# A change to a kernel

A Trainium2 kernel in raw Bass. Each change is traced through the code before it is run; then its result is given, and at the end why.

## The inputs

The reference program's inputs, by name, type and shape:

~~~text
x: float32 [2, 256, 128]
ctx_1024: float32 [2, 512, 128]
mask_BxS2_bf1: bool [2, 512]
mask_BxS2_bk0: bool [2, 512]
L0_attn_Wq: float32 [128, 128]
L0_attn_Aq: float32 [128, 8]
L0_attn_Bq: float32 [8, 128]
L0_attn_Wk: float32 [128, 128]
L0_attn_Ak: float32 [128, 8]
L0_attn_Bk: float32 [8, 128]
L0_attn_Wv: float32 [128, 128]
L0_attn_Av: float32 [128, 8]
L0_attn_Bv: float32 [8, 128]
L0_attn_Wp: float32 [128, 128]
L0_xattn_ln1_s: float32 [128]
L0_xattn_ln1_b: float32 [128]
L0_xattn_lnc_s: float32 [128]
L0_xattn_lnc_b: float32 [128]
L0_xattn_Wq: float32 [128, 1024]
L0_xattn_Wkv: float32 [128, 2048]
L0_xattn_null_kv: float32 [2, 64]
L0_xattn_Wo: float32 [1024, 128]
L0_xattn_lno_s: float32 [128]
L0_xattn_lno_b: float32 [128]
L0_ffn_gate_w: float32 [8, 128]
L0_ffn_balance_bias: float32 [8]
L0_ffn_w1: float32 [8, 256, 128]
L0_ffn_w2: float32 [8, 128, 256]
L1_attn_Wq: float32 [128, 128]
L1_attn_bq: float32 [128]
L1_attn_Wk: float32 [128, 128]
L1_attn_bk: float32 [128]
L1_attn_Wv: float32 [128, 128]
L1_attn_bv: float32 [128]
L1_attn_Wo: float32 [128, 128]
L1_attn_bo: float32 [128]
L1_xattn_Wq: float32 [128, 128]
L1_xattn_bq: float32 [128]
L1_xattn_Wk: float32 [128, 128]
L1_xattn_bk: float32 [128]
L1_xattn_Wv: float32 [128, 128]
L1_xattn_bv: float32 [128]
L1_xattn_Wo: float32 [128, 128]
L1_xattn_bo: float32 [128]
L1_ffn_gate_w: float32 [64, 128]
L1_ffn_gate_b: float32 [64]
L1_ffn_w1: float32 [64, 88, 128]
L1_ffn_w2: float32 [64, 128, 88]
L1_ffn_w3: float32 [64, 88, 128]
L1_ffn_ws1: float32 [176, 128]
L1_ffn_ws2: float32 [128, 176]
L1_ffn_ws3: float32 [176, 128]
~~~

## The kernel

This version passes the check below. Parts that the changes do not touch are left out, as marked.

~~~python
from contextlib import ExitStack
import numpy as np
import concourse.bass as bass
from concourse import mybir
P = 128
B, T, S2 = 2, 256, 512
N = B * T
NT = N // P
H = 16
DH = P // H
XC = 8
XD = 64
E0, F0, K0 = 8, 256, 2
E1, F1, K1, CAP = 64, 88, 6, 64
W = 64
PAD = T + W
EPS_POST, EPS_X = 1e-5, 1e-6
BIG = 1e30
BLK = 384
F32, F16, BF16, U8 = mybir.dt.float32, mybir.dt.float16, mybir.dt.bfloat16, mybir.dt.uint8
ALU = mybir.AluOpType
ACT = mybir.ActivationFunctionType
AX = mybir.AxisListType.X
ds = bass.ds
COLS = ["ln1_s", "ln1_b", "lnc_s", "lnc_b", "a1_bq", "a1_bk", "a1_bv", "x1_bq", "x1_bk", "x1_bv"]
ROWS = ["lno_s", "lno_b", "a1_bo", "x1_bo"]
C_ID, C_HM, C_SL, C_REL, C_WIN, C_NH, C_HALF, C_LT = 0, 128, 144, 160, 544, 1056, 1312, 1314
C_ALL = C_LT + E0 * E0
G_CUM, G_ONE, G_ID, G_SLOT = 0, 128, 640, 768
G_ALL = G_SLOT + E1 * CAP
V_UP, PR_UP = 64.0, 2048.0
# ... lines 32 to 47 left out
    g = np.zeros((P, G_ALL), np.float16)
    g[:, G_CUM:G_CUM + P] = p[:, None] <= j[None]
    g[:, G_ONE:G_ONE + 512] = 1
    g[:, G_ID:G_ID + P] = np.eye(P)
    g[:, G_SLOT:G_SLOT + E1 * CAP] = np.arange(E1 * CAP)[None] // E1 + 1
    return c, g
def decoder(nc, x, ctx, mask_x0, mask_x1, consts, halfs, cols, rows, gate_rows, lora, w_a0, w_x0, wo_x0, null_kv,
            gate0, w_e0, w_a1, w_x1, gate1, w13_e1, w2_e1, ws13, ws2, out):
    with ExitStack() as stack:
        def sb(name, shape, dt=F32):
            return stack.enter_context(nc.sbuf_tensor(name, shape, dt))
        def sem(name):
            return stack.enter_context(nc.semaphore(name))
        ps = stack.enter_context(nc.psum_tensor("ps", [P, 8, 512], F32))
        PT_BANK, O_BANK, Y_BANK = 4, 6, 7
# ... lines 63 to 74 left out
        nkv = sb("nkv", [P, 2])
        wo_all = sb("wo_all", [P, H, P])
# ... lines 77 to 81 left out
        RING = 4
# ... lines 83 to 86 left out
        X = sb("X", [P, NT, P])
        XB = sb("XB", [P, NT, P])
        R = sb("R", [P, NT, P])
        XT = sb("XT", [P, N])
        XN = sb("XN", [P, NT, P])
        XTP = sb("XTP", [P, B, PAD])
        C = sb("C", [P, 8, P])
        CN = sb("CN", [P, 8, P])
        CNT = sb("CNT", [P, B * S2])
        CT = sb("CT", [P, N])
        QT = sb("QT", [P, N])
        KT = sb("KT", [P, B * PAD])
        V = sb("V", [P, 8, P])
        OT = sb("OT", [P, N])
        Kh = sb("Kh", [P, 2, B * PAD])
        VM = P + 16
        Vh = sb("Vh", [P, 2, 8, VM])
        region = sb("region", [P, 8192])
        def part_of(buffer, first, **sizes):
            names = " ".join(sizes)
            width = int(np.prod(list(sizes.values())))
            return buffer[:, first:first + width].rearrange(f"p ({names}) -> p {names}", **sizes)
        NS = part_of(region, 0, i=2, c=1024)
        PR = part_of(region, 2048, i=2, c=1024)
        PTS = part_of(region, 4096, i=2, c=1024)
        NM = sb("NM", [P, 2, 4])
        MN = sb("MN", [P, 2, 4])
        RS = sb("RS", [P, 2, 4])
        RI = sb("RI", [P, 2, 4])
# ... lines 116 to 120 left out
        ve = sb("ve", [P, 4])
        rstd = sb("rstd", [P, 4])
        negpad = sb("negpad", [P, B, S2])
        negrel = sb("negrel", [P, B, BLK])
        zh = sb("zh", [P, P], F16)
        region2 = sb("region2", [P, 5120])
        QC = part_of(region2, 0, i=2, c=N)
        KC = part_of(region2, 1024, i=2, c=B * S2)
        VC = region2[:, 3072:5120].bitcast(F16).rearrange("p (i t h two d) -> p i t h two d", i=2, t=8, h=2, two=2)
        PRH, PRL = (region[:, 6144 + 1024 * k:7168 + 1024 * k].bitcast(F16).rearrange("p (i c) -> p i c", i=2)
                    for k in range(2))
        PTH, PTL = (region[:, 4096 + 1024 * k:5120 + 1024 * k].bitcast(F16).rearrange("p (i c) -> p i c", i=2)
                    for k in range(2))
        PT16 = ps[:, PT_BANK:PT_BANK + 2, :].bitcast(F16)
        OC = sb("OC", [P, 2, 2, N])
        nk2 = sb("nk2", [P, 2])
        nv16 = part_of(region, 6144, a=H, b=H)
        nvo = sb("nvo", [H, P])
        SN = sb("SN", [P, 2, NT, 2])
        DN = sb("DN", [P, 2, 2])
        PN = sb("PN", [P, 2, 2])
        TS = sb("TS", [P, 2, 2])
        PNN = sb("PNN", [P, NT, H])
        PNT = sb("PNT", [H, N])
        Z0 = sb("Z0", [P, NT, E0])
# ... lines 146 to 157 left out
        MC = sb("MC", [P, B])
        MVB = sb("MVB", [P, B])
# ... lines 160 to 163 left out
        MX = sb("MX", [P, NT])
        NMX = sb("NMX", [P, NT])
        SX = sb("SX", [P, NT])
        EX = part_of(CNf, 0, t=NT, e=E1)
        SC = part_of(CNf, 256, t=NT, e=E1)
        SB = part_of(CNf, 512, t=NT, e=E1)
        T8 = sb("T8", [P, NT, 8])
        GTM = part_of(CNf, 768, t=NT, e=E1)
        EQM = part_of(npf, 0, t=NT, e=E1)
        LEAD = E1 // 2
        SCAN = sb("SCAN", [P, 2, NT, LEAD + E1])
        ROOM = sb("ROOM", [P, NT])
        SEL = part_of(npf, 256, t=NT, e=E1)
        SELh = sb("SELh", [P, NT, E1], F16)
        WT = part_of(npf, 512, t=NT, e=E1)
        XH = sb("XH", [P, NT, P], F16)
        XL = sb("XL", [P, NT, P], F16)
        QS = sb("QS", [P, NT, E1], F16)
        PH = region[:].bitcast(F16).rearrange("p (t s e) -> p t s e", t=NT, s=CAP)
        XBT = part_of(region2, 0, e=E1, s=CAP)
        e0f = e0w[:].rearrange("p e k f -> p (e k f)")
        ZG = part_of(e0f[0:F1, :], 0, k=2, n=N)
        ZH = part_of(e0f[0:F1, :], 1024, k=2, n=N)
        PM = part_of(e0f, 2048, i=2, n=N)
        GG = sb("GG", [F1, 2, 2 * CAP])
        HG = sb("HG", [F1, 2, 2 * CAP])
        PW = sb("PW", [P, 2, NT, 2 * CAP])
        YS = sb("YS", [P, 2, P])
# ... lines 192 to 211 left out
        turned = sem("turned")
# ... lines 213 to 286 left out
        SEL_DONE = 19
        LAST = 3
        def run_steps(eng, steps, step, before=4, unroll=2):
            for t in range(before):
                step(t, t % 2)
            with eng.Fori(before // unroll, steps // unroll) as i:
                for k in range(unroll):
                    step(unroll * i + k, k % 2)
            for t in range(steps, steps + LAST):
                step(t, t % 2)
        def run_pairs(eng, pair):
            for t in range(RING):
                pair(t, t)
            with eng.Fori(1, PAIRS // RING) as i:
                for r in range(RING):
                    pair(RING * i + r, r)
            for t in range(PAIRS, PAIRS + 2):
                pair(t, t % RING)
        def known(t):
            return isinstance(t, int)
# ... lines 307 to 315 left out
        pads = sem("pads")
# ... lines 317 to 345 left out
        PAIRS = E1 // 2
        block = stack.enter_context(nc.Block())
        @block.sync
        def _(sp):
            sp.dma_start(X[:], x.rearrange("(t p) d -> p t d", p=P)).then_inc(ld.x, 16)
            sp.dma_start(cs[:], consts).then_inc(ld.consts, 16)
            sp.dma_start(lora_sb[:], lora).then_inc(ld.lora, 16)
            sp.dma_start(wa0[:], w_a0).then_inc(ld.w_a0, 16)
            sp.dma_start(C[:], ctx.rearrange("(t p) d -> p t d", p=P)).then_inc(ld.ctx, 16)
            sp.dma_start(vec[:], cols).then_inc(ld.vectors, 16)
            sp.dma_start(row[:], rows.broadcast_to([P, len(ROWS), P])).then_inc(ld.vectors, 16)
            sp.dma_start(grow[:], gate_rows.broadcast_to([P, E0 + E1])).then_inc(ld.vectors, 16)
            sp.dma_start(mask_words[:, 0], mask_x0.broadcast_to([P, B, S2 // 4])).then_inc(ld.mask, 16)
            sp.dma_start(mask_words[:, 1], mask_x1.broadcast_to([P, B, S2 // 4])).then_inc(ld.mask, 16)
            sp.dma_start(hs[:], halfs).then_inc(ld.halfs, 16)
            sp.dma_start(wo_all[:], wo_x0).then_inc(ld.wo_all, 16)
            sp.dma_start(g0w[:], gate0).then_inc(ld.gate0, 16)
            sp.dma_start(e0w[:], w_e0).then_inc(ld.w_e0, 16)
            sp.dma_start(wa1[:], w_a1).then_inc(ld.w_a1, 16)
            sp.dma_start(wx1[:], w_x1).then_inc(ld.late, 16)
            sp.dma_start(g1w[:], gate1).then_inc(ld.late, 16)
            sp.dma_start(ws13_sb[:], ws13).then_inc(ld.late, 16)
            sp.dma_start(ws2_sb[:], ws2).then_inc(ld.late, 16)
            sp.dma_start(nkv[:], null_kv).then_inc(ld.nkv, 16)
            sp.dma_start(x0ring[:, 0], w_x0[0]).then_inc(x0.w_even, 16)
            sp.dma_start(x0ring[:, 1], w_x0[1]).then_inc(x0.w_odd, 16)
            with sp.Fori(1, XC // 2) as i:
                for k, arrived in ((0, x0.w_even), (1, x0.w_odd)):
                    sp.wait_ge(x0.v_ps, 2 * i + k - 1)
                    sp.dma_start(x0ring[:, k], w_x0[ds(2 * i + k, 1)].rearrange("a p k d -> (a p) k d")).then_inc(arrived, 16)
            ring_full = (e1.w0, e1.w1, e1.w2, e1.w3)
            for r in range(RING):
# ... lines 378 to 390 left out
        def _(pool):
            nc.gpsimd.memset(zero[:], 0.0)
            nc.gpsimd.memset(mhalf[:], -0.5)
            nc.gpsimd.memset(zcol[:], 0.0)
            nc.gpsimd.memset(zh[:], 0.0)
            nc.gpsimd.memset(mean_col[:], 1.0 / S2)
            nc.gpsimd.memset(SCAN[:], 0.0)
            nc.gpsimd.memset(Vh[:], 0.0)
            nc.gpsimd.memset(XTP[:], 0.0).then_inc(const_ready, 1)
            pool.wait_ge(ld.consts, 16)
            def root(n):
                pool.wait_ge(const_ready, 1)
                pool.wait_ge(ln_var, n + 1)
                nc.gpsimd.tensor_tensor(rstd[:], ve[:], mhalf[:], ALU.pow).then_inc(ln_rstd, 1)
            def masked_heads(s):
                window = s.kind == "window"
                width = B * PAD if window else N
                tiles = 8 if window else NT
                pool.wait_ge(s.k_out, 1)
                pool.wait_ge(s.act_out, 2)
                pool.wait_ge(const_ready, 1)
                def step(t, p):
                    if not known(t) or t < H:
                        if not known(t) or t >= 2:
                            pool.wait_ge(s.scores, t - 1)
                            pool.wait_ge(const_ready, 1)
                        nc.gpsimd.tensor_tensor(Kh[:, p, 0:width], KT[:, 0:width],
                                                cs[:, ds(t + C_HM, 1)].broadcast_to([P, width]),
                                                ALU.mult).then_inc(s.kh_ready, 1)
                    if not known(t) or t >= 2:
                        if not known(t) or t >= 4:
                            pool.wait_ge(s.heads, t - 3)
                            pool.wait_ge(const_ready, 1)
                        nc.gpsimd.tensor_copy(Vh[:, p, 0:tiles, ds(8 * t - 16, 8)],
                                              zero[:, 0:8 * tiles].rearrange("p (t d) -> p t d", t=tiles)
# ... lines 426 to 428 left out
                        nc.gpsimd.tensor_copy(Vh[:, p, 0:tiles, ds(8 * t, 8)],
                                              V[:, 0:tiles, ds(8 * t - 16, 8)]).then_inc(s.vh_ready, 1)
                for t in range(4):
                    step(t, t % 2)
# ... lines 433 to 437 left out
                for p in range(2):
                    pool.wait_ge(s.heads, H)
                    nc.gpsimd.tensor_copy(Vh[:, p, 0:tiles, 8 * (H + p):8 * (H + p) + 8],
                                          zero[:, 0:8 * tiles].rearrange("p (t d) -> p t d", t=tiles)
                                          ).then_inc(s.pool_chain, 1)
                pool.wait_ge(s.pool_chain, H + 2)
            root(0)
            root(1)
            masked_heads(a0)
            root(2)
            pool.wait_ge(ln_done, 3)
            pool.wait_ge(ld.vectors, 48)
            nc.gpsimd.tensor_tensor(XB[:], X[:], row[:, 1, :].unsqueeze(1).broadcast_to([P, NT, P]),
                                    ALU.add).then_inc(x0.base, 1)
            root(3)
            root(4)
            root(5)
            root(6)
            nc.gpsimd.memset(KT[:].rearrange("p (b k) -> p b k", b=B)[:, :, 0:W], 0.0).then_inc(pads, 1)
            pool.wait_ge(pads, 1)
            pool.wait_ge(ln_done, 7)
            nc.gpsimd.tensor_tensor(XB[:], X[:], row[:, 2, :].unsqueeze(1).broadcast_to([P, NT, P]),
                                    ALU.add).then_inc(a1.bias_added, 1)
            masked_heads(a1)
            root(7)
            pool.wait_ge(ln_done, 8)
            nc.gpsimd.tensor_tensor(XB[:], X[:], row[:, 3, :].unsqueeze(1).broadcast_to([P, NT, P]),
                                    ALU.add).then_inc(x1.bias_added, 1)
# ... lines 466 to 469 left out
        def _(pe):
            def turn(n, k, bank=Y_BANK):
                for t in range(NT):
                    last = nc.tensor.transpose(ps[:, bank, t * P:(t + 1) * P], k[:, t, :], ident)
                last.then_inc(turned, 1)
            def head_steps(s):
                window = s.kind == "window"
# ... lines 477 to 536 left out
            def out_proj(s, w):
                pe.wait_ge(s.act_out, 3)
                for t in range(NT):
                    last = nc.tensor.matmul(ps[:, Y_BANK, t * P:(t + 1) * P], OT[:, t * P:(t + 1) * P], w[:, 3, :],
                                            start=True, stop=True)
                last.then_inc(s.proj, 1)
# ... lines 543 to 551 left out
            pe.wait_ge(turned_out, 1)
            nc.tensor.matmul(ps[:, 1, :], wa0[:, 0, :], XT[:], start=True, stop=True).then_inc(a0.proj, 1)
            nc.tensor.matmul(ps[:, 2, :], wa0[:, 1, :], XT[:], start=True, stop=True).then_inc(a0.proj, 1)
            for t in range(NT):
                last = nc.tensor.matmul(ps[:, 3, t * P:(t + 1) * P], XT[:, t * P:(t + 1) * P], wa0[:, 2, :],
# ... lines 557 to 559 left out
            pe.wait_ge(a0.k_out, 1)
            pe.wait_ge(ld.halfs, 16)
            pe.wait_ge(const_ready, 1)
            head_steps(a0)
            out_proj(a0, wa0)
            for k, src in enumerate((CN[:, 0:4], CN[:, 4:8], None)):
# ... lines 566 to 568 left out
                else:
                    pe.wait_ge(ld.ctx, 16)
                    for t in range(NT):
                        last = nc.tensor.transpose(ps[:, 2, t * P:(t + 1) * P], C[:, 4 * (t // 2) + t % 2, :], ident)
                    last.then_inc(turned, 1)
            pe.wait_ge(x0.null_w, 1)
            pe.wait_ge(ld.wo_all, 16)
            for h in range(H):
                last = nc.tensor.matmul(ps[0:H, 3, 0:P], nv16[:, h, :], wo_all[:, h, :],
                                        start=(h == 0), stop=(h == H - 1))
            last.then_inc(x0.nvo_ps, 1)
            def project_q(c, p):
                pe.wait_ge(x0.w_odd if p else x0.w_even, 16 * (c // 2 + 1) if known(c) else (c - p) * 8 + 16)
                nc.tensor.matmul(ps[:, 0, :], x0ring[:, p, 0, :], XT[:], start=True, stop=True).then_inc(x0.q_ps, 1)
            def project_k(c, p):
                for b in range(B):
                    last = nc.tensor.matmul(ps[:, 2 + b, :], x0ring[:, p, 1, :], CNT[:, b * S2:(b + 1) * S2],
                                            start=True, stop=True)
                last.then_inc(x0.k_ps, 1)
            def project_v(c, p):
                for t in range(8):
                    last = nc.tensor.matmul(ps[:, t // 4, (t % 4) * P:(t % 4 + 1) * P], CNT[:, t * P:(t + 1) * P],
                                            x0ring[:, p, 2, :], start=True, stop=True)
                last.then_inc(x0.v_ps, 1)
            def null_scores(c, p):
                pe.wait_ge(x0.q, c + 1)
                for t in range(NT):
                    last = nc.tensor.matmul(ps[:, 2, 2 * t:2 * t + 2], QC[:, p, t * P:(t + 1) * P], nk2[:],
                                            start=True, stop=True)
                last.then_inc(x0.sn_ps, 1)
            def out_chunk(c, p):
                for k in range(2):
                    for t in range(NT):
                        nc.tensor.matmul(ps[:, Y_BANK, t * P:(t + 1) * P], OC[:, p, k, t * P:(t + 1) * P],
                                         wo_all[:, ds(2 * c + k, 1), :].rearrange("p a d -> p (a d)"),
                                         start=False, stop=False, skip_group_check=True)
            def unit(c, cp, j, last_chunk=False):
                u, p = 4 * c + j, j % 2
                if not known(u) or u < 4 * XC:
                    if j == 0:
                        pe.wait_ge(x0.v, c + 1)
                        pe.wait_ge(x0.v_low, c + 1)
                    elif j == 1:
                        pe.wait_ge(x0.sn, c + 1)
                    elif last_chunk:
                        pe.wait_ge(x0.neg, u - 1)
                    else:
                        pe.wait_ge(x0.k if j == 3 else x0.q, c + 2)
                    b, r = j // 2, XD * p
                    for k in range(2):
                        last = nc.tensor.matmul(ps[:, 2 * p + k, :], QC[r:r + XD, cp, b * T + k * P:b * T + (k + 1) * P],
                                                KC[r:r + XD, cp, b * S2:(b + 1) * S2], start=True, stop=True)
                    last.then_inc(x0.scores, 1)
                    if j == 3 and not last_chunk:
                        pe.wait_ge(x0.neg, 4 * c + 3)
                        project_v(c + 1, 1 - cp)
                if not known(u) or 2 <= u < 4 * XC + 2:
                    for part, (src, ready, used) in enumerate(((PRH, x0.high, x0.flip_act), (PRL, x0.probs, x0.flip_dve))):
                        pe.wait_ge(ready, u - 1)
                        if not known(u) or u >= 3:
                            pe.wait_ge(used, u - 2)
                        for kt in range(4):
                            for k in range(2):
                                last = nc.tensor.transpose(PT16[:, part, kt * T + k * P:kt * T + (k + 1) * P],
                                                           src[:, p, k * S2 + kt * P:k * S2 + (kt + 1) * P], ident16)
                        last.then_inc(x0.flipped, 1)
                if (not known(u) or u >= 3) and (j < 3 or not known(c) or c < XC):
                    vp, w = (cp, 0) if j == 3 else (1 - cp, j + 1)
                    b, h = w // 2, w % 2
                    if not known(u) or u >= 4:
                        pe.wait_ge(x0.oc, u - 3)
                    for part, (src, ready) in enumerate(((PTH, x0.flip_act), (PTL, x0.flip_dve))):
                        pe.wait_ge(ready, u - 2)
                        for kt in range(4):
                            last = nc.tensor.matmul(ps[:, O_BANK, 0:T],
                                                    VC[:, vp, 4 * b + kt, h].rearrange("p two d -> p (two d)"),
                                                    src[:, 1 - p, kt * T:(kt + 1) * T],
                                                    start=(kt == 0 and part == 0), stop=(kt == 3 and part == 1))
                    last.then_inc(x0.heads, 1)
                if j == 0 and (not known(c) or c >= 2):
                    pe.wait_ge(x0.oc, 4 * c - 4)
                    out_chunk(c - 2, cp)
                if not known(u) or u < 4 * XC:
                    if j == 1 and not last_chunk:
                        pe.wait_ge(x0.neg, 4 * c + 1)
                        project_q(c + 1, 1 - cp)
                        pe.wait_ge(x0.neg, 4 * c + 2)
                        project_k(c + 1, 1 - cp)
                    if j == 3 and not last_chunk:
                        pe.wait_ge(x0.neg, 4 * c + 4)
                        null_scores(c + 1, 1 - cp)
            pe.wait_ge(ln_done, 4)
            pe.wait_ge(a0.resid, 1)
            turn(3, XN)
            pe.wait_ge(turned_out, 5)
            project_q(0, 0)
            project_k(0, 0)
            pe.wait_ge(x0.q, 1)
            project_v(0, 0)
            pe.wait_ge(x0.k, 1)
            null_scores(0, 0)
            nc.tensor.matmul(ps[:, Y_BANK, :], zh[:], hs[:, G_ONE:G_ONE + 512], start=True, stop=False,
                             skip_group_check=True)
            for j in range(8):
                unit(j // 4, j // 4, j % 4)
            with pe.Fori(1, XC // 2 - 1) as i:
                for j in range(8):
# ... lines 676 to 678 left out
            for j in range(3):
                unit(XC, 0, j)
            pe.wait_ge(x0.oc, 4 * XC)
            out_chunk(XC - 1, 1)
            pe.wait_ge(x0.probs, 4 * XC)
            for t in range(NT):
                last = nc.tensor.transpose(ps[0:H, 0, t * P:(t + 1) * P], PNN[:, t, :], ident)
            last.then_inc(x0.pnt_ps, 1)
            pe.wait_ge(x0.pnt, 1)
            pe.wait_ge(x0.nvo, 1)
            for t in range(NT):
                last = nc.tensor.matmul(ps[:, Y_BANK, t * P:(t + 1) * P], PNT[:, t * P:(t + 1) * P], nvo[:],
# ... lines 691 to 701 left out
            def hidden(e):
                for k in range(2):
                    if e >= 2:
                        pe.wait_ge(e0.silu, 2 * (e - 2) + k + 1)
                    nc.tensor.matmul(ps[:, 2 * (e % 2) + k, :], e0w[:, e, 0, k * P:(k + 1) * P], XT[:],
                                     start=True, stop=True).then_inc(e0.hidden, 1)
# ... lines 708 to 832 left out
        def _(act):
            nc.scalar.preload_act_table(ACT.Exp)
            def head_steps(s):
                window = s.kind == "window"
                def step(t, p):
# ... lines 838 to 851 left out
                    if not known(t) or 2 <= t < H + 2:
# ... lines 853 to 855 left out
                        w = 512 if window else BLK
                        nc.scalar.copy(PTS[:, p, 0:w], ps[:, PT_BANK, 0:w]).then_inc(s.flip_act, 1)
                run_steps(act, H, step)
            def heads_out(s, bias):
                act.wait_ge(s.heads, H)
                nc.scalar.activation(OT[:], ps[:, O_BANK, :], ACT.Identity, bias=bias).then_inc(s.act_out, 1)
            act.wait_ge(turned, 1)
            nc.scalar.copy(XT[:], ps[:, Y_BANK, :]).then_inc(turned_out, 1)
            act.wait_ge(a0.proj, 1)
            nc.scalar.mul(QT[:], ps[:, 1, :], DH ** -0.5).then_inc(a0.act_out, 1)
            act.wait_ge(a0.proj, 3)
            nc.scalar.copy(V[:, 0:NT, :], ps[:, 3, :].rearrange("p (t d) -> p t d", t=NT)).then_inc(a0.act_out, 1)
            head_steps(a0)
            act.wait_ge(const_ready, 1)
            heads_out(a0, zcol[:])
            act.wait_ge(ld.vectors, 48)
            for k in range(2):
                act.wait_ge(turned, k + 2)
                nc.scalar.activation(CNT[:, k * S2:(k + 1) * S2], ps[:, k, :], ACT.Identity, bias=vec[:, 3:4],
                                     scale=vec[:, 2:3]).then_inc(turned_out, 1)
            act.wait_ge(turned, 4)
            nc.scalar.copy(CT[:], ps[:, 2, :]).then_inc(turned_out, 1)
            act.wait_ge(x0.nvo_ps, 1)
            nc.scalar.copy(nvo[:], ps[0:H, 3, 0:P]).then_inc(x0.nvo, 1)
            act.wait_ge(turned, 5)
            nc.scalar.activation(XT[:], ps[:, Y_BANK, :], ACT.Identity, bias=vec[:, 1:2],
                                 scale=vec[:, 0:1]).then_inc(turned_out, 1)
            def q_out(c, p):
                act.wait_ge(x0.q_ps, c + 1)
                nc.scalar.mul(QC[:, p, :], ps[:, 0, :], -H ** -0.5).then_inc(x0.q, 1)
            def k_out(c, p):
                act.wait_ge(x0.k_ps, c + 1)
                nc.scalar.copy(KC[:, p, :].rearrange("p (b k) -> p b k", b=B), ps[:, 2:4, :]).then_inc(x0.k, 1)
            def v_out(c, p):
                act.wait_ge(x0.v_ps, c + 1)
                nc.scalar.mul(VC[:, p, :, :, 0, :].rearrange("p t h d -> p (t h) d"),
                              ps[:, 0:2, :].rearrange("p b (t d) -> p (b t) d", d=XD), V_UP).then_inc(x0.v, 1)
            def unit(c, cp, j, last_chunk=False):
                u, p = 4 * c + j, j % 2
                if not known(u) or u >= 4:
                    act.wait_ge(x0.heads, u - 3)
                    nc.scalar.mul(OC[:, 1 - cp, p, (j // 2) * T:(j // 2 + 1) * T],
                                  ps[:, O_BANK, 0:T], 1 / (V_UP * PR_UP)).then_inc(x0.oc, 1)
                if not known(u) or u < 4 * XC:
                    if j == 3 and not last_chunk:
                        v_out(c + 1, 1 - cp)
                    act.wait_ge(x0.peak, u + 1)
                    if not known(u) or u >= 2:
                        act.wait_ge(x0.probs, u - 1)
                    for k in range(2):
                        nc.scalar.activation(PR[:, p, k * S2:(k + 1) * S2], NS[:, p, k * S2:(k + 1) * S2], ACT.Exp,
                                             bias=NM[:, p, k:k + 1], scale=-1.0, accum_out=RS[:, p, k:k + 1])
                    nc.scalar.activation(PN[:, p, :], DN[:, p, :], ACT.Exp).then_inc(x0.exps, 1)
                if not known(u) or 2 <= u < 4 * XC + 2:
                    act.wait_ge(x0.flipped, 2 * u - 3)
                    if not known(u) or u >= 4:
                        act.wait_ge(x0.heads, u - 3)
                    nc.scalar.copy(PTH[:, p, :], PT16[:, 0, :]).then_inc(x0.flip_act, 1)
                if (not known(u) or u < 4 * XC) and not last_chunk and j == 1:
                    q_out(c + 1, 1 - cp)
                    k_out(c + 1, 1 - cp)
            q_out(0, 0)
            k_out(0, 0)
            v_out(0, 0)
            for j in range(8):
                unit(j // 4, j // 4, j % 4)
            with act.Fori(1, XC // 2 - 1) as i:
                for j in range(8):
                    unit(2 * i + j // 4, j // 4, j % 4)
            for j in range(8):
                unit(XC - 2 + j // 4, j // 4, j % 4, last_chunk=j >= 4)
            for j in range(4):
                unit(XC, 0, j)
            act.wait_ge(x0.pnt_ps, 1)
            nc.scalar.mul(PNT[:], ps[0:H, 0, :], 1 / PR_UP).then_inc(x0.pnt, 1)
            act.wait_ge(turned, 6)
            nc.scalar.copy(XT[:], ps[:, 0, :]).then_inc(turned_out, 1)
            act.wait_ge(e0.route, 1)
            nc.scalar.activation(EZ0[:], Z0[:], ACT.Exp, scale=-1.0).then_inc(e0.ez, 1)
            for e in range(E0):
                for k in range(2):
# ... lines 937 to 939 left out
                    nc.scalar.activation(H0[:, e % 2, k, :], ps[:, 2 * (e % 2) + k, :], ACT.Silu).then_inc(e0.silu, 1)
            act.wait_ge(turned, 7)
            nc.scalar.copy(XTP[:, :, W:], ps[:, Y_BANK, :].rearrange("p (b t) -> p b t", b=B)).then_inc(turned_out, 1)
            act.wait_ge(a1.proj, 1)
            act.wait_ge(x1m.bq, 1)
# ... lines 945 to 995 left out
        def _(dve):
            def norm(n, src, dst, eps):
                if n:
                    dve.wait_ge(ln_done, n)
                for t in range(NT):
                    last = nc.vector.bn_stats(st[:, t, :], src[:, t, :])
                last.then_inc(ln_chain, 1)
                dve.wait_ge(ln_chain, 2 * n + 1)
                for t in range(NT):
                    last = nc.vector.bn_aggr(mv[:, t, :], st[:, t, :])
                last.then_inc(ln_chain, 1)
                dve.wait_ge(ln_chain, 2 * n + 2)
                nc.vector.tensor_scalar(ve[:], mv[:, :, 1], eps, None, ALU.add).then_inc(ln_var, 1)
                dve.wait_ge(ln_rstd, n + 1)
                for t in range(NT):
                    last = nc.vector.tensor_scalar(dst[:, t, :], src[:, t, :], mv[:, t, 0:1], rstd[:, t:t + 1],
                                                   ALU.subtract, ALU.mult)
                last.then_inc(ln_done, 1)
# ... lines 1014 to 1063 left out
            dve.wait_ge(weff_ps, 1)
            dve.wait_ge(ld.w_a0, 16)
            nc.vector.scalar_tensor_tensor(wa0[:, 0:3, :], ps[:, 0, 0:3 * P].rearrange("p (k d) -> p k d", k=3), 2.0,
                                           wa0[:, 0:3, :], ALU.mult, ALU.add).then_inc(weff, 1)
            dve.wait_ge(a0.proj, 2)
            nc.vector.tensor_copy(KT[:, 0:N], ps[:, 2, :]).then_inc(a0.k_out, 1)
            dve.wait_ge(ld.ctx, 16)
            norm(0, C[:, 0:4], CN[:, 0:4], EPS_X)
            norm(1, C[:, 4:8], CN[:, 4:8], EPS_X)
            dve.wait_ge(ld.nkv, 16)
            nc.vector.tensor_scalar(nk2[:], cs[:, C_HALF:C_HALF + 2], nkv[:, 0:1], None, ALU.mult)
            nc.vector.tensor_scalar(nv16[:].rearrange("p c h -> p (c h)"), cs[:, C_NH:C_NH + H * H], nkv[:, 1:2], None,
# ... lines 1076 to 1081 left out
                                    ALU.add).then_inc(a0.resid, 1)
            dve.wait_ge(a0.resid, 1)
            norm(2, R, X, EPS_POST)
            dve.wait_ge(ln_done, 3)
            norm(3, X, XN, EPS_X)
            dve.wait_ge(x0.negpad, 1)
            def null_out(c, p):
                dve.wait_ge(x0.sn_ps, c + 1)
                nc.vector.tensor_copy(SN[:, p], ps[:, 2, 0:2 * NT].rearrange("p (t h) -> p t h", t=NT)
                                      ).then_inc(x0.sn, 1)
            def value_low(c, p):
                dve.wait_ge(x0.v, c + 1)
                nc.vector.scalar_tensor_tensor(VC[:, p, :, :, 1, :].rearrange("p t h d -> p (t h) d"),
                                               ps[:, 0:2, :].rearrange("p b (t d) -> p (b t) d", d=XD), V_UP,
                                               VC[:, p, :, :, 0, :].rearrange("p t h d -> p (t h) d"),
                                               ALU.mult, ALU.subtract).then_inc(x0.v_low, 1)
            def unit(c, cp, j, last_chunk=False):
                u, p = 4 * c + j, j % 2
                b = j // 2
                if not known(u) or 1 <= u < 4 * XC + 1:
                    q = 1 - p
                    pb, pc = ((j - 1) // 2, c) if j else (1, c - 1)
                    dve.wait_ge(x0.exps, u)
                    for k in range(2):
                        last = nc.vector.tensor_scalar(TS[:, q, k:k + 1], RS[:, q, k:k + 1], PN[:, q, k:k + 1], 1 / PR_UP,
                                                       ALU.add, ALU.mult)
                    last.then_inc(x0.sums, 1)
                    dve.wait_ge(x0.sums, 2 * u - 1)
                    nc.vector.reciprocal(RI[:, q, 0:2], TS[:, q, :]).then_inc(x0.sums, 1)
                    dve.wait_ge(x0.sums, 2 * u)
                    for k in range(2):
                        last = nc.vector.tensor_scalar(PRH[:, q, k * S2:(k + 1) * S2], PR[:, q, k * S2:(k + 1) * S2],
                                                       RI[:, q, k:k + 1], None, ALU.mult)
                    last.then_inc(x0.high, 1)
                if not known(u) or u < 4 * XC:
                    if j == 0:
                        dve.wait_ge(x0.sn, c + 1)
                    dve.wait_ge(x0.scores, u + 1)
                    ns = NS[:, p, :].rearrange("p (k s) -> p k s", k=2)
                    null = SN[:, cp, 2 * b:2 * b + 2, p]
                    nc.vector.tensor_copy(NM[:, p, 0:2], null)
                    for k in range(2):
                        last = nc.vector.tensor_tensor_reduce(out=ns[:, k, :], in0=ps[:, 2 * p + k, :],
                                                              in1=negpad[:, b, :], scale=1.0, scalar=3e38,
                                                              op0=ALU.add, op1=ALU.min, accum_out=MN[:, p, k:k + 1])
                    last.then_inc(x0.neg, 1)
                    dve.wait_ge(x0.neg, u + 1)
                    nc.vector.tensor_tensor(NM[:, p, 0:2], MN[:, p, 0:2], NM[:, p, 0:2], ALU.min).then_inc(x0.low, 1)
                    dve.wait_ge(x0.low, u + 1)
                    nc.vector.tensor_tensor(DN[:, p, :], NM[:, p, 0:2], null, ALU.subtract).then_inc(x0.peak, 1)
                    if j == 3 and not last_chunk:
                        value_low(c + 1, 1 - cp)
                        null_out(c + 1, 1 - cp)
                if not known(u) or 1 <= u < 4 * XC + 1:
                    nc.vector.tensor_tensor(PNN[:, 2 * pb:2 * pb + 2, ds(2 * pc + q, 1)], PN[:, q, :].unsqueeze(2),
                                            RI[:, q, 0:2].unsqueeze(2), ALU.mult)
                    dve.wait_ge(x0.high, u)
                    for k in range(2):
                        last = nc.vector.scalar_tensor_tensor(PRL[:, q, k * S2:(k + 1) * S2], PR[:, q, k * S2:(k + 1) * S2],
                                                              RI[:, q, k:k + 1], PRH[:, q, k * S2:(k + 1) * S2],
                                                              ALU.mult, ALU.subtract)
                    last.then_inc(x0.probs, 1)
                if not known(u) or 2 <= u < 4 * XC + 2:
                    dve.wait_ge(x0.flipped, 2 * u - 2)
                    if not known(u) or u >= 4:
                        dve.wait_ge(x0.heads, u - 3)
                    nc.vector.tensor_copy(PTL[:, p, :], PT16[:, 1, :]).then_inc(x0.flip_dve, 1)
            value_low(0, 0)
            null_out(0, 0)
            for j in range(8):
                unit(j // 4, j // 4, j % 4)
            with dve.Fori(1, XC // 2 - 1) as i:
                for j in range(8):
                    unit(2 * i + j // 4, j // 4, j % 4)
            for j in range(8):
# ... lines 1157 to 1171 left out
            def then(ins):
                chained[0] += 1
                ins.then_inc(e0.comb, 1)
                dve.wait_ge(e0.comb, chained[0])
            def by_expert(a):
                return a.unsqueeze(3).broadcast_to([P, NT, E0, E0])
            def by_rival(a):
                return a.unsqueeze(2).broadcast_to([P, NT, E0, E0])
# ... lines 1180 to 1206 left out
                last.then_inc(e0.acc, 1)
            dve.wait_ge(e0.acc, E0)
            norm(6, R, X, EPS_POST)
            dve.wait_ge(ld.vectors, 48)
            nc.vector.tensor_scalar(scaled_bq[:, 0:1], vec[:, 4:5], DH ** -0.5, None, ALU.mult)
            nc.vector.tensor_scalar(scaled_bq[:, 1:2], vec[:, 7:8], DH ** -0.5, None, ALU.mult).then_inc(x1m.bq, 1)
            dve.wait_ge(pads, 1)
            dve.wait_ge(a1.proj, 2)
            nc.vector.tensor_scalar(KT[:].rearrange("p (b k) -> p b k", b=B)[:, :, W:],
                                    ps[:, 1, :].rearrange("p (b t) -> p b t", b=B), vec[:, 5:6], None,
                                    ALU.add).then_inc(a1.k_out, 1)
            head_steps(a1)
            dve.wait_ge(a1.proj, 4)
# ... lines 1220 to 1235 left out
            dve.wait_ge(x1.proj, 1)
            nc.vector.tensor_scalar(KT[:, 0:N], ps[:, 1, :], vec[:, 8:9], None, ALU.add).then_inc(x1.k_out, 1)
            dve.wait_ge(x1m.rel, 2)
            dve.wait_ge(x1m.flag, 2)
# ... lines 1240 to 1251 left out
            def each(a):
                return a.unsqueeze(2).broadcast_to([P, NT, E1])
            chosen = [0]
            def then1(ins):
                chosen[0] += 1
                ins.then_inc(e1.sel, 1)
                dve.wait_ge(e1.sel, chosen[0])
# ... lines 1259 to 1325 left out
def kernel(**inputs):
    import concourse.bacc as bacc
    from concourse.bass_utils import run_bass_kernel_spmd
    def a(name):
        return np.asarray(inputs[name])
    def t(name):
        return a(name).T
    consts, halfs = shape_constants()
    zeros = np.zeros
    arrays = {
# ... lines 1336 to 1346 left out
        "lora": np.stack([a("L0_attn_Bq"), a("L0_attn_Bk"), a("L0_attn_Bv"),
                          t("L0_attn_Aq"), t("L0_attn_Ak"), t("L0_attn_Av")], 1),
        "w_a0": np.stack([t("L0_attn_Wq"), t("L0_attn_Wk"), t("L0_attn_Wv"), t("L0_attn_Wp")], 1),
        "w_x0": np.stack([a("L0_xattn_Wq").reshape(P, XC, P).transpose(1, 0, 2),
                          a("L0_xattn_Wkv")[:, :XC * P].reshape(P, XC, P).transpose(1, 0, 2),
                          a("L0_xattn_Wkv")[:, XC * P:].reshape(P, XC, P).transpose(1, 0, 2)], 2),
        "wo_x0": np.concatenate([a("L0_xattn_Wo").reshape(H, XD, P).transpose(1, 0, 2)] * 2),
        "null_kv": np.concatenate([t("L0_xattn_null_kv")] * 2),
        "gate0": t("L0_ffn_gate_w"),
        "w_e0": np.stack([a("L0_ffn_w1").transpose(2, 0, 1),
                          a("L0_ffn_w2").reshape(E0, P, 2, P).transpose(3, 0, 2, 1).reshape(P, E0, F0)], 2),
        "w_a1": np.stack([t("L1_attn_Wq"), t("L1_attn_Wk"), t("L1_attn_Wv"), t("L1_attn_Wo")], 1),
        "w_x1": np.stack([a("L1_xattn_Wq"), a("L1_xattn_Wk"), a("L1_xattn_Wv"), a("L1_xattn_Wo")], 1),
# ... lines 1360 to 1367 left out
    for name, v in arrays.items():
        arrays[name] = v = np.ascontiguousarray(v)
        args.append(nc.dram_tensor(f"in_{name}", v.shape, mybir.dt.from_np(v.dtype), kind="ExternalInput").ap())
    result = nc.dram_tensor("out_0", (N, P), F32, kind="ExternalOutput").ap()
# ... lines 1372 to 1375 left out
~~~

## The check

Each version is built for the chip and then run in the instruction-level simulator with its race detector on. The run must end, and the outputs must be finite and agree with the reference within bounds. A version can fail by a data race, a semaphore race, a deadlock, NaN or inf, wrong values, a read of memory that it has not written, or a refusal by the build. The simulator fills memory that was never written with NaN and refuses most reads of bytes that still belong to an earlier tile.

## Change 1, to the kernel above

~~~diff
--- before.py
+++ after.py
@@ -51,7 +51,7 @@
     g[:, G_ID:G_ID + P] = np.eye(P)
     g[:, G_SLOT:G_SLOT + E1 * CAP] = np.arange(E1 * CAP)[None] // E1 + 1
     return c, g
-def decoder(nc, x, ctx, mask_x0, mask_x1, consts, halfs, cols, rows, gate_rows, lora, w_a0, w_x0, wo_x0, null_kv,
+def decoder(nc, x, ctx, mask_x0, mask_x1, consts, halfs, cols, rows, gate_rows, lora, w_a0, w_x0, wq_t_x0, wo_x0, null_kv,
             gate0, w_e0, w_a1, w_x1, gate1, w13_e1, w2_e1, ws13, ws2, out):
     with ExitStack() as stack:
         def sb(name, shape, dt=F32):
@@ -124,7 +124,7 @@
         negrel = sb("negrel", [P, B, BLK])
         zh = sb("zh", [P, P], F16)
         region2 = sb("region2", [P, 5120])
-        QC = part_of(region2, 0, i=2, c=N)
+        QC = (part_of(region2, 0, h=2, c=N), part_of(CN[:].rearrange("p t d -> p (t d)"), 0, h=2, c=N))
         KC = part_of(region2, 1024, i=2, c=B * S2)
         VC = region2[:, 3072:5120].bitcast(F16).rearrange("p (i t h two d) -> p i t h two d", i=2, t=8, h=2, two=2)
         PRH, PRL = (region[:, 6144 + 1024 * k:7168 + 1024 * k].bitcast(F16).rearrange("p (i c) -> p i c", i=2)
@@ -136,7 +136,9 @@
         nk2 = sb("nk2", [P, 2])
         nv16 = part_of(region, 6144, a=H, b=H)
         nvo = sb("nvo", [H, P])
-        SN = sb("SN", [P, 2, NT, 2])
+        wqt = part_of(region, 6400, c=XC, d=P)
+        WN = sb("WN", [P, H])
+        SN = sb("SN", [P, NT, H])
         DN = sb("DN", [P, 2, 2])
         PN = sb("PN", [P, 2, 2])
         TS = sb("TS", [P, 2, 2])
@@ -358,6 +360,8 @@
             sp.dma_start(mask_words[:, 0], mask_x0.broadcast_to([P, B, S2 // 4])).then_inc(ld.mask, 16)
             sp.dma_start(mask_words[:, 1], mask_x1.broadcast_to([P, B, S2 // 4])).then_inc(ld.mask, 16)
             sp.dma_start(hs[:], halfs).then_inc(ld.halfs, 16)
+            sp.dma_start(nkv[:], null_kv).then_inc(ld.nkv, 16)
+            sp.dma_start(wqt, wq_t_x0).then_inc(ld.wo_all, 16)
             sp.dma_start(wo_all[:], wo_x0).then_inc(ld.wo_all, 16)
             sp.dma_start(g0w[:], gate0).then_inc(ld.gate0, 16)
             sp.dma_start(e0w[:], w_e0).then_inc(ld.w_e0, 16)
@@ -366,7 +370,6 @@
             sp.dma_start(g1w[:], gate1).then_inc(ld.late, 16)
             sp.dma_start(ws13_sb[:], ws13).then_inc(ld.late, 16)
             sp.dma_start(ws2_sb[:], ws2).then_inc(ld.late, 16)
-            sp.dma_start(nkv[:], null_kv).then_inc(ld.nkv, 16)
             sp.dma_start(x0ring[:, 0], w_x0[0]).then_inc(x0.w_even, 16)
             sp.dma_start(x0ring[:, 1], w_x0[1]).then_inc(x0.w_odd, 16)
             with sp.Fori(1, XC // 2) as i:
@@ -396,6 +399,8 @@
             nc.gpsimd.memset(mean_col[:], 1.0 / S2)
             nc.gpsimd.memset(SCAN[:], 0.0)
             nc.gpsimd.memset(Vh[:], 0.0)
+            nc.gpsimd.memset(QC[0][XD:P, 0, :], 0.0)
+            nc.gpsimd.memset(QC[0][0:XD, 1, :], 0.0)
             nc.gpsimd.memset(XTP[:], 0.0).then_inc(const_ready, 1)
             pool.wait_ge(ld.consts, 16)
             def root(n):
@@ -450,11 +455,14 @@
             nc.gpsimd.tensor_tensor(XB[:], X[:], row[:, 1, :].unsqueeze(1).broadcast_to([P, NT, P]),
                                     ALU.add).then_inc(x0.base, 1)
             root(3)
+            pool.wait_ge(turned, 3)
+            nc.gpsimd.memset(QC[1][XD:P, 0, :], 0.0)
+            nc.gpsimd.memset(QC[1][0:XD, 1, :], 0.0).then_inc(pads, 1)
             root(4)
             root(5)
             root(6)
             nc.gpsimd.memset(KT[:].rearrange("p (b k) -> p b k", b=B)[:, :, 0:W], 0.0).then_inc(pads, 1)
-            pool.wait_ge(pads, 1)
+            pool.wait_ge(pads, 2)
             pool.wait_ge(ln_done, 7)
             nc.gpsimd.tensor_tensor(XB[:], X[:], row[:, 2, :].unsqueeze(1).broadcast_to([P, NT, P]),
                                     ALU.add).then_inc(a1.bias_added, 1)
@@ -572,10 +580,13 @@
                         last = nc.tensor.transpose(ps[:, 2, t * P:(t + 1) * P], C[:, 4 * (t // 2) + t % 2, :], ident)
                     last.then_inc(turned, 1)
             pe.wait_ge(x0.null_w, 1)
-            pe.wait_ge(ld.wo_all, 16)
+            pe.wait_ge(ld.wo_all, 32)
             for h in range(H):
                 last = nc.tensor.matmul(ps[0:H, 3, 0:P], nv16[:, h, :], wo_all[:, h, :],
                                         start=(h == 0), stop=(h == H - 1))
+            last.then_inc(x0.nvo_ps, 1)
+            for c in range(XC):
+                last = nc.tensor.matmul(ps[:, 3, P + 2 * c:P + 2 * c + 2], wqt[:, c, :], nk2[:], start=True, stop=True)
             last.then_inc(x0.nvo_ps, 1)
             def project_q(c, p):
                 pe.wait_ge(x0.w_odd if p else x0.w_even, 16 * (c // 2 + 1) if known(c) else (c - p) * 8 + 16)
@@ -590,12 +601,6 @@
                     last = nc.tensor.matmul(ps[:, t // 4, (t % 4) * P:(t % 4 + 1) * P], CNT[:, t * P:(t + 1) * P],
                                             x0ring[:, p, 2, :], start=True, stop=True)
                 last.then_inc(x0.v_ps, 1)
-            def null_scores(c, p):
-                pe.wait_ge(x0.q, c + 1)
-                for t in range(NT):
-                    last = nc.tensor.matmul(ps[:, 2, 2 * t:2 * t + 2], QC[:, p, t * P:(t + 1) * P], nk2[:],
-                                            start=True, stop=True)
-                last.then_inc(x0.sn_ps, 1)
             def out_chunk(c, p):
                 for k in range(2):
                     for t in range(NT):
@@ -609,15 +614,18 @@
                         pe.wait_ge(x0.v, c + 1)
                         pe.wait_ge(x0.v_low, c + 1)
                     elif j == 1:
-                        pe.wait_ge(x0.sn, c + 1)
+                        if known(c) and c == 0:
+                            pe.wait_ge(x0.k, 1)
+                        else:
+                            pe.wait_ge(x0.neg, 4 * c)
                     elif last_chunk:
                         pe.wait_ge(x0.neg, u - 1)
                     else:
                         pe.wait_ge(x0.k if j == 3 else x0.q, c + 2)
-                    b, r = j // 2, XD * p
+                    b = j // 2
                     for k in range(2):
-                        last = nc.tensor.matmul(ps[:, 2 * p + k, :], QC[r:r + XD, cp, b * T + k * P:b * T + (k + 1) * P],
-                                                KC[r:r + XD, cp, b * S2:(b + 1) * S2], start=True, stop=True)
+                        last = nc.tensor.matmul(ps[:, 2 * p + k, :], QC[cp][:, p, b * T + k * P:b * T + (k + 1) * P],
+                                                KC[:, cp, b * S2:(b + 1) * S2], start=True, stop=True)
                     last.then_inc(x0.scores, 1)
                     if j == 3 and not last_chunk:
                         pe.wait_ge(x0.neg, 4 * c + 3)
@@ -654,19 +662,21 @@
                         project_q(c + 1, 1 - cp)
                         pe.wait_ge(x0.neg, 4 * c + 2)
                         project_k(c + 1, 1 - cp)
-                    if j == 3 and not last_chunk:
-                        pe.wait_ge(x0.neg, 4 * c + 4)
-                        null_scores(c + 1, 1 - cp)
             pe.wait_ge(ln_done, 4)
             pe.wait_ge(a0.resid, 1)
             turn(3, XN)
             pe.wait_ge(turned_out, 5)
             project_q(0, 0)
             project_k(0, 0)
+            pe.wait_ge(x0.nvo, 2)
+            for t in range(NT):
+                last = nc.tensor.matmul(ps[:, Y_BANK, t * H:(t + 1) * H], XT[:, t * P:(t + 1) * P], WN[:],
+                                        start=True, stop=True)
+            last.then_inc(x0.sn_ps, 1)
             pe.wait_ge(x0.q, 1)
             project_v(0, 0)
-            pe.wait_ge(x0.k, 1)
-            null_scores(0, 0)
+            pe.wait_ge(pads, 1)
+            pe.wait_ge(x0.sn, 1)
             nc.tensor.matmul(ps[:, Y_BANK, :], zh[:], hs[:, G_ONE:G_ONE + 512], start=True, stop=False,
                              skip_group_check=True)
             for j in range(8):
@@ -877,12 +887,17 @@
             nc.scalar.copy(CT[:], ps[:, 2, :]).then_inc(turned_out, 1)
             act.wait_ge(x0.nvo_ps, 1)
             nc.scalar.copy(nvo[:], ps[0:H, 3, 0:P]).then_inc(x0.nvo, 1)
+            act.wait_ge(x0.nvo_ps, 2)
+            nc.scalar.copy(WN[:], ps[:, 3, P:P + H]).then_inc(x0.nvo, 1)
             act.wait_ge(turned, 5)
             nc.scalar.activation(XT[:], ps[:, Y_BANK, :], ACT.Identity, bias=vec[:, 1:2],
                                  scale=vec[:, 0:1]).then_inc(turned_out, 1)
             def q_out(c, p):
                 act.wait_ge(x0.q_ps, c + 1)
-                nc.scalar.mul(QC[:, p, :], ps[:, 0, :], -H ** -0.5).then_inc(x0.q, 1)
+                for k in range(2):
+                    r = XD * k
+                    last = nc.scalar.mul(QC[p][r:r + XD, k, :], ps[r:r + XD, 0, :], -H ** -0.5)
+                last.then_inc(x0.q, 1)
             def k_out(c, p):
                 act.wait_ge(x0.k_ps, c + 1)
                 nc.scalar.copy(KC[:, p, :].rearrange("p (b k) -> p b k", b=B), ps[:, 2:4, :]).then_inc(x0.k, 1)
@@ -1085,10 +1100,6 @@
             dve.wait_ge(ln_done, 3)
             norm(3, X, XN, EPS_X)
             dve.wait_ge(x0.negpad, 1)
-            def null_out(c, p):
-                dve.wait_ge(x0.sn_ps, c + 1)
-                nc.vector.tensor_copy(SN[:, p], ps[:, 2, 0:2 * NT].rearrange("p (t h) -> p t h", t=NT)
-                                      ).then_inc(x0.sn, 1)
             def value_low(c, p):
                 dve.wait_ge(x0.v, c + 1)
                 nc.vector.scalar_tensor_tensor(VC[:, p, :, :, 1, :].rearrange("p t h d -> p (t h) d"),
@@ -1114,12 +1125,10 @@
                                                        RI[:, q, k:k + 1], None, ALU.mult)
                     last.then_inc(x0.high, 1)
                 if not known(u) or u < 4 * XC:
-                    if j == 0:
-                        dve.wait_ge(x0.sn, c + 1)
                     dve.wait_ge(x0.scores, u + 1)
                     ns = NS[:, p, :].rearrange("p (k s) -> p k s", k=2)
-                    null = SN[:, cp, 2 * b:2 * b + 2, p]
-                    nc.vector.tensor_copy(NM[:, p, 0:2], null)
+                    null = SN[:, 2 * b:2 * b + 2, ds(2 * c + p, 1)]
+                    nc.vector.tensor_scalar(NM[:, p, 0:2].unsqueeze(2), null, 1.0, None, ALU.mult)
                     for k in range(2):
                         last = nc.vector.tensor_tensor_reduce(out=ns[:, k, :], in0=ps[:, 2 * p + k, :],
                                                               in1=negpad[:, b, :], scale=1.0, scalar=3e38,
@@ -1128,10 +1137,9 @@
                     dve.wait_ge(x0.neg, u + 1)
                     nc.vector.tensor_tensor(NM[:, p, 0:2], MN[:, p, 0:2], NM[:, p, 0:2], ALU.min).then_inc(x0.low, 1)
                     dve.wait_ge(x0.low, u + 1)
-                    nc.vector.tensor_tensor(DN[:, p, :], NM[:, p, 0:2], null, ALU.subtract).then_inc(x0.peak, 1)
+                    nc.vector.tensor_tensor(DN[:, p, :].unsqueeze(2), NM[:, p, 0:2].unsqueeze(2), null, ALU.subtract).then_inc(x0.peak, 1)
                     if j == 3 and not last_chunk:
                         value_low(c + 1, 1 - cp)
-                        null_out(c + 1, 1 - cp)
                 if not known(u) or 1 <= u < 4 * XC + 1:
                     nc.vector.tensor_tensor(PNN[:, 2 * pb:2 * pb + 2, ds(2 * pc + q, 1)], PN[:, q, :].unsqueeze(2),
                                             RI[:, q, 0:2].unsqueeze(2), ALU.mult)
@@ -1147,7 +1155,9 @@
                         dve.wait_ge(x0.heads, u - 3)
                     nc.vector.tensor_copy(PTL[:, p, :], PT16[:, 1, :]).then_inc(x0.flip_dve, 1)
             value_low(0, 0)
-            null_out(0, 0)
+            dve.wait_ge(x0.sn_ps, 1)
+            nc.vector.tensor_scalar(SN[:], ps[:, Y_BANK, 0:NT * H].rearrange("p (t h) -> p t h", t=NT), -H ** -0.5, None,
+                                    ALU.mult).then_inc(x0.sn, 1)
             for j in range(8):
                 unit(j // 4, j // 4, j % 4)
             with dve.Fori(1, XC // 2 - 1) as i:
@@ -1210,7 +1220,7 @@
             dve.wait_ge(ld.vectors, 48)
             nc.vector.tensor_scalar(scaled_bq[:, 0:1], vec[:, 4:5], DH ** -0.5, None, ALU.mult)
             nc.vector.tensor_scalar(scaled_bq[:, 1:2], vec[:, 7:8], DH ** -0.5, None, ALU.mult).then_inc(x1m.bq, 1)
-            dve.wait_ge(pads, 1)
+            dve.wait_ge(pads, 2)
             dve.wait_ge(a1.proj, 2)
             nc.vector.tensor_scalar(KT[:].rearrange("p (b k) -> p b k", b=B)[:, :, W:],
                                     ps[:, 1, :].rearrange("p (b t) -> p b t", b=B), vec[:, 5:6], None,
@@ -1350,6 +1360,7 @@
         "w_x0": np.stack([a("L0_xattn_Wq").reshape(P, XC, P).transpose(1, 0, 2),
                           a("L0_xattn_Wkv")[:, :XC * P].reshape(P, XC, P).transpose(1, 0, 2),
                           a("L0_xattn_Wkv")[:, XC * P:].reshape(P, XC, P).transpose(1, 0, 2)], 2),
+        "wq_t_x0": t("L0_xattn_Wq").reshape(XC, P, P).transpose(1, 0, 2),
         "wo_x0": np.concatenate([a("L0_xattn_Wo").reshape(H, XD, P).transpose(1, 0, 2)] * 2),
         "null_kv": np.concatenate([t("L0_xattn_null_kv")] * 2),
         "gate0": t("L0_ffn_gate_w"),
~~~

### Trace

1. Hunks in order.
- Signature: new input `wq_t_x0`.
- `QC` becomes a pair [P,2,512]: `QC[0]` = region2 cols 0..1023, `QC[1]` = all of `CN`.
- New `wqt` = region cols 6400..7423, `WN` [P,16], `SN` now [P,4,16].
- SP: `nkv` load moved earlier; `wqt` load added on `ld.wo_all`.
- Pool: two memsets of `QC[0]` halves at the start; after `root(3)`, wait `turned>=3`, two memsets of `QC[1]`, `pads`+1; later wait `pads>=2`.
- PE: `ld.wo_all>=32`; eight matmuls into `ps[:,3,128:144]`, second `x0.nvo_ps` increment.
- PE: `null_scores` removed; j==1 wait changed; score matmuls use 128 partitions; four matmuls into `ps[:,Y_BANK,0:64]`; waits `x0.nvo>=2`, `pads>=1`, `x0.sn>=1`.
- ACT: copy `ps[:,3,128:144]` to `WN`; `q_out` split into two halves.
- DVE: `null_out` removed; `SN` written once; `null` indexed by `ds(2*c+p,1)`; `pads>=2`.
- Host: `wq_t_x0` array.

2. Who else owns region cols 6400..7423? `NS` is 0..2047, `PR` 2048..4095, `PTS` 4096..6143, `nv16` 6144..6399. So `wqt` misses the a0 buffers as declared. It overlaps `PRH` (6144..7167) and `PRL` (7168..8191), first written by DVE in unit 1 after `x0.exps>=1`. That follows `x0.peak`, `x0.scores`, and a PE matmul issued after the `wqt` matmuls; the Trainium skill (PSUM — Partial Sum Buffer) states that matmuls start and complete in program order. The DMA is complete before them through `ld.wo_all>=32`, the full count of both loads. Closed. The bodies of `head_steps` are partly left out.

3. Bank 3, the new matmuls. PE issues sixteen matmuls into `ps[0:H, 3, 0:P]` and `last.then_inc(x0.nvo_ps, 1)` makes the value 1. With no wait between, PE issues `nc.tensor.matmul(ps[:, 3, P + 2 * c:P + 2 * c + 2], wqt[:, c, :], nk2[:], start=True, stop=True)` for c=0 (cols 128..129) through c=7 (cols 142..143), partitions 0..127. ACT has `act.wait_ge(x0.nvo_ps, 1)` followed by `nc.scalar.copy(nvo[:], ps[0:H, 3, 0:P])`, reading bank 3, partitions 0..15, quadrant 0.

4. Does anything order that ACT read against the eight PE writes? ACT is released at value 1, raised by matmul h=15, before the eight. The value 2 is awaited only on the next ACT line, after the copy. PE's next waits after the eight are `ln_done>=4` and `a0.resid>=1`; `x0.nvo` is awaited only later, at `pe.wait_ge(x0.nvo, 2)`. ACT's earlier waits (`turned>=4`) come from instructions before the `nvo` group. Neither direction has an edge. The columns are disjoint (0..127 against 128..143), yet the same page states that a TensorE write and a ScalarE read on one bank and quadrant collide even at disjoint columns, and that PSUM must be guarded by bank and quadrant, not by address. The eight matmuls write all four quadrants, quadrant 0 included. This is an unordered PSUM bank conflict that exists on every schedule. The `start=True` flags clear bits only, so the finished `nvo` data survive.

5. The `WN` copy waits `nvo_ps>=2`. The next bank 3 writer is `project_k(0,0)` (banks 2, 3), after `turned_out>=5`. ACT increments before the XT activation: XT copy 1, CNT 2 and 3, CT 4; the XT activation gives 5 and is queued after both bank 3 copies on ACT's FIFO queue. The passing `nvo` copy has the same shape.

6. `QC[1]` over `CN`. PE's `turned` increments: 1 XT, 2 and 3 the two `CN` halves, matching `act.wait_ge(turned, k + 2)`. Pool's `turned>=3` therefore follows the last printed reads of `CN`, which follow DVE's `norm(0)`, `norm(1)` writes. The memsets cover partitions 64..127 of h=0 and 0..63 of h=1; `q_out` writes the complementary partitions. PE waits `pads>=1` before unit 0; `QC[1]` is first read at unit 4. The increment sits on the second memset only; the two touch different Q7 cores' partitions. The Trainium skill (GPSIMD Engine Reference) says each core takes instructions in turn but cores are not joined between instructions; completion needs all eight cores, so the first memset's cores have moved on. `CNf` is defined in omitted lines; its uses belong to the later e1 stage.

7. `pads` counts. First increment after `root(3)`, second after `root(6)`. PE's wait for 1 could be met only by the first, since `root(4..6)` depends on norms downstream of PE's units. Pool and DVE wait for 2, both increments. No cycle: `root(3)` needs `ln_var>=4`, and `turned>=3` is long past.

8. Null scores in bank 7. `turn(3, XN)` writes it; ACT's read gives `turned_out` 5, awaited. The four matmuls write cols 0..63 after `x0.nvo>=2`. DVE runs `value_low(0,0)` first, needing `x0.v>=1`; PE issues `project_v(0,0)` before `pe.wait_ge(x0.sn, 1)`, so no deadlock. The zeroing matmul follows `x0.sn>=1`, closing the DVE read.

9. Removed waits. At j==1 PE writes banks 2, 3. For c=0 the last reader is `k_out(0,0)`: `x0.k>=1`. For c=1 it is DVE unit 3, the fourth `x0.neg` increment: `neg>=4`; c=7 gives 28, unit 27. At j==0, c=0, `KC` and `QC` readiness: `x0.v>=1` comes from `v_out`, queued on ACT behind `q_out` and `k_out`; `x0.q>=1` is awaited directly, while the direct `pe.wait_ge(x0.k, 1)` before unit 0 is gone and reappears only at j==1. The `KC` read in unit 0 rests on ACT's FIFO order through `x0.v`. DVE's first read of `SN` follows `x0.scores>=1`, which follows PE's `x0.sn>=1`.

10. Values. `wqt[d,c,i] = Wq[i, 128c+d]`; the product with `nk2` [128,2] gives `WN[i, 2c+h]`. `XT.T @ WN` scaled by `-H ** -0.5` equals the old negated query times `nk2`. `ds(2*c+p,1)` runs 0 at unit 0, 9 at c=4,p=1, 15 at the end, within 16. The 128-partition score matmul multiplies the other head's keys by zeros. PSUM reads start at partitions 0 and 64 with 4-byte dtypes; all operands are legal. SBUF growth is a few hundred bytes.

11. Weighing. Values, counts and shapes hold, and no wait cycle appears. The first fault met is step 4: the `nvo` copy out of bank 3, quadrant 0, is unordered with the eight new matmuls into the same bank, on every schedule. The forecast is a data race of the PSUM bank kind; a pass remains possible only if the detector compares bytes rather than banks.

Verdict before the run: it fails with a data race (chance of passing: 22 in 100).

### Result

The version failed with a data race.

~~~text
RaceCondition: Serialization hazard (Pool instruction with Q7 core 4 writing SBUF partitions 64-79 then Pool instruction with Q7 core 0 writing SBUF partitions 64-79): the earlier instruction is Pool instruction #11 and engine Pool is only synchronized with Pool instructions through #4 when the current instruction issues; two Q7 cores both reading, or both writing, the same 16 SBUF partitions at the same time can corrupt data and hang the Pool engine (seen on trn2 hardware). Make the Pool engine wait for the earlier instruction's completion before it issues the current one.
Earlier instruction:
I-184 :  PL Memset out=[dt.float32@Vh_set:[[2304, 128], [1, 2304]]] mode=Const constant=0 
Current instruction:
I-185 :  PL Memset out=[dt.float32@region2_set+327680:[[5120, 64], [1, 512]]] mode=Const constant=0 
~~~

## Trying a fix

The earlier instruction, I-184 (Pool #11), is `nc.gpsimd.memset(Vh[:], 0.0)`, which starts at partition 0, so core 4 writes partitions 64-79. The current one, I-185, is the added `nc.gpsimd.memset(QC[0][XD:P, 0, :], 0.0)`: offset 327680 is 64 rows of 5120, and cores count from that start, so core 0 takes 64-79. Pool has waited only through #4. The added `QC[1]` pair repeats the slip: its second memset starts at 0 with no wait after the first. A repair needs a wait at each change of start, or one start throughout. Clearing each buffer from partition 0 needs no new count; `q_out` later fills its halves. Step 4's bank 3 conflict is separate; one wait on `x0.nvo` closes it.

~~~diff
--- before.py
+++ after.py
@@ -400,6 +400,5 @@
             nc.gpsimd.memset(SCAN[:], 0.0)
             nc.gpsimd.memset(Vh[:], 0.0)
-            nc.gpsimd.memset(QC[0][XD:P, 0, :], 0.0)
-            nc.gpsimd.memset(QC[0][0:XD, 1, :], 0.0)
+            nc.gpsimd.memset(QC[0][:], 0.0)
             nc.gpsimd.memset(XTP[:], 0.0).then_inc(const_ready, 1)
             pool.wait_ge(ld.consts, 16)
@@ -457,6 +456,5 @@
             root(3)
             pool.wait_ge(turned, 3)
-            nc.gpsimd.memset(QC[1][XD:P, 0, :], 0.0)
-            nc.gpsimd.memset(QC[1][0:XD, 1, :], 0.0).then_inc(pads, 1)
+            nc.gpsimd.memset(QC[1][:], 0.0).then_inc(pads, 1)
             root(4)
             root(5)
@@ -586,4 +584,5 @@
                                         start=(h == 0), stop=(h == H - 1))
             last.then_inc(x0.nvo_ps, 1)
+            pe.wait_ge(x0.nvo, 1)
             for c in range(XC):
                 last = nc.tensor.matmul(ps[:, 3, P + 2 * c:P + 2 * c + 2], wqt[:, c, :], nk2[:], start=True, stop=True)
~~~

Both clears now start at partition 0, so each core keeps its own partitions. They also cover halves that `q_out` writes: ACT waits `const_ready` before `QC[0]`, and for `QC[1]` its `x0.q_ps` count of 2 comes after PE's wait on `pads`. `x0.nvo` reaches 1 from the first nvo matmuls alone, so the new wait makes no cycle. The main risk is an overlap with region or `CN` in left-out lines. Chance of passing: 80 in 100.

The patched version passed the check.

The run confirms the first two edits together, without a run on a chip. The full-height clears cure the fault. The wait on `x0.nvo`, tested by no run alone, gives up the overlap of the eight matmuls with the `nvo` copy. "its second memset starts at 0 with no wait after the first" names the wrong pair: those two share no partition, so nothing is needed between them. A wait is therefore not needed "at each change of start", only where a different core takes the same 16 partitions. The `QC[1]` hazard is the first memset behind `root(3)`.

## Why change 1 failed

The deciding rule comes from the message: two Q7 cores must not both write, or both read, the same 16 partitions unsynchronized, even in different tensors. The Trainium skill (GPSIMD Engine Reference) says consecutive Pool instructions are no barrier between cores. Before the change, the neighbours of the `Vh` memset, `SCAN` and `XTP`, spanned all 128 partitions, so each core kept its own. For the chip, the message reports corruption and hangs on trn2.

The trace in hindsight. The outcome was reached by a wrong cause. Step 4 decided it; no step examined the `QC[0]` memsets listed in step 1.

Step 11, "The first fault met is step 4": the run stopped earlier, among Pool's opening memsets. Step 6, "different Q7 cores' partitions": with cores counted from the operand's start, both `QC[1]` halves use cores 0-3, on different partitions. That leaves the pair itself clean, but not its first memset behind `root(3)`.

The bank 3 conflict of step 4 was not reported in the failing run, which stopped before it. The patched version orders it with `pe.wait_ge(x0.nvo, 1)`, so no run shows whether the check would have refused it. Steps 2 and 6 rested on left-out lines (`head_steps`, `CNf`).

To carry over. When a change adds a Pool compute instruction, compare the start partitions of its operands with those of the earlier Pool instructions whose completion the Pool engine itself has not waited for, and do the same for the Pool instructions after it. Where the starts differ, a different Q7 core may write, or read, the same 16 partitions in both, even in another tensor; there a wait or an explicit drain is needed.
